# Mamba residual scaling moved from the Vector engine to the Scalar engine, with the TensorE window reordered

A Trainium2 kernel in raw Bass, reviewed for correctness before it was run.

## The reference

~~~python
import numpy as np
import jax
import jax.numpy as jnp
def _softmax(x, axis=-1):
    return jax.nn.softmax(x, axis=axis)
def _gelu(x):
    return jax.nn.gelu(x, approximate=True)
def _silu(x):
    return jax.nn.silu(x)
def _sigmoid(x):
    return jax.nn.sigmoid(x)
def _layernorm(x, axis=-1, eps=1e-05):
    m = jnp.mean(x, axis=axis, keepdims=True)
    v = jnp.var(x, axis=axis, keepdims=True)
    return (x - m) / jnp.sqrt(v + eps)
def _scatter_add(tgt, idx, src, axis=0):
    return tgt.at[idx].add(src)
def _segment_sum(src, seg, n):
    return jax.ops.segment_sum(src, seg, n)
kernel_name = 'mk_macaron_d1_jaxref_r8_c07d61'
def setup_inputs(seed: int=0):
    np.random.seed(seed)
    _w = jnp.asarray
    def _L0_attn_setup():
        import jax, jax.numpy as jnp
        import numpy as np
        D_MODEL, D_INNER, D_STATE, DT_RANK, D_CONV = (128, 256, 16, 64, 4)
        B, L = (2, 256)
        def _rmsnorm(x, w, eps=1e-05):
            return x * jax.lax.rsqrt(jnp.mean(x * x, axis=-1, keepdims=True) + eps) * w
        def _causal_depthwise_conv(x, conv_w, conv_b):
            K = conv_w.shape[1]
            xp = jnp.pad(x, ((0, 0), (K - 1, 0), (0, 0)))
            Lx = x.shape[1]
            out = conv_b
            for k in range(K):
                out = out + xp[:, k:k + Lx, :] * conv_w[:, k]
            return out
        def _selective_scan(x, delta, Bm, Cm, A):
            h0 = jnp.zeros((x.shape[0], A.shape[0], A.shape[1]), x.dtype)
            def step(h, inp):
                xt, dt, bt, ct = inp
                A_bar = jnp.exp(dt[..., None] * A)
                h = A_bar * h + (dt * xt)[..., None] * bt[:, None, :]
                y = jnp.einsum('ben,bn->be', h, ct)
                return (h, y)
            xs = tuple((jnp.swapaxes(a, 0, 1) for a in (x, delta, Bm, Cm)))
            _, ys = jax.lax.scan(step, h0, xs)
            return jnp.swapaxes(ys, 0, 1)
        key = jax.random.key(seed)
        ks = jax.random.split(key, 14)
        s = lambda k, shp, fan: jax.random.normal(k, shp, jnp.float32) / np.sqrt(fan)
        return {'resid': jax.random.normal(ks[0], (B, L, D_MODEL), jnp.float32), 'norm_w': jnp.ones((D_MODEL,), jnp.float32), 'skip_w': s(ks[1], (D_INNER, D_MODEL), D_MODEL), 'in_w': s(ks[2], (D_INNER, D_MODEL), D_MODEL), 'conv_w': s(ks[3], (D_INNER, D_CONV), D_CONV), 'conv_b': jnp.zeros((D_INNER,), jnp.float32), 'wd1': s(ks[4], (DT_RANK, D_INNER), D_INNER), 'wd2': s(ks[5], (D_INNER, DT_RANK), DT_RANK), 'wd2_b': jnp.zeros((D_INNER,), jnp.float32), 'wb': s(ks[6], (D_STATE, D_INNER), D_INNER), 'wc': s(ks[7], (D_STATE, D_INNER), D_INNER), 'A_log': jax.random.normal(ks[8], (D_INNER, D_STATE), jnp.float32), 'W_D': jnp.ones((D_INNER,), jnp.float32), 'out_w': s(ks[9], (D_MODEL, D_INNER), D_INNER)}
    _L0_attn_in = _L0_attn_setup()
    def _L0_ffn_setup():
        import jax, jax.numpy as jnp
        import numpy as np
        B, S, D, F, E = (1, 128, 128, 512, 8)
        EPS = 1e-05
        def _sublayer(xs, g, b, W1e, b1e, W2e, b2e):
            mu = jnp.mean(xs, axis=-1, keepdims=True)
            var = jnp.mean(jnp.square(xs - mu), axis=-1, keepdims=True)
            h = (xs - mu) * jax.lax.rsqrt(var + EPS) * g + b
            return xs + jax.nn.relu(h @ W1e.T + b1e) @ W2e.T + b2e
        key = jax.random.key(seed)
        ks = jax.random.split(key, 4)
        x = jax.random.normal(ks[0], (B, S, D), jnp.float32)
        centroids = jax.random.normal(ks[1], (E, D), jnp.float32) * 0.1
        gamma = jnp.ones((E, D), jnp.float32)
        beta = jnp.zeros((E, D), jnp.float32)
        W1 = jax.random.normal(ks[2], (E, F, D), jnp.float32) * 0.02
        b1 = jnp.zeros((E, F), jnp.float32)
        W2 = jax.random.normal(ks[3], (E, D, F), jnp.float32) * 0.02
        b2 = jnp.zeros((E, D), jnp.float32)
        return {'x': x, 'centroids': centroids, 'gamma': gamma, 'beta': beta, 'W1': W1, 'b1': b1, 'W2': W2, 'b2': b2}
    _L0_ffn_in = _L0_ffn_setup()
    _d = {'L0_attn_resid': _L0_attn_in['resid'], 'L0_attn_norm_w': _L0_attn_in['norm_w'], 'L0_attn_skip_w': _L0_attn_in['skip_w'], 'L0_attn_in_w': _L0_attn_in['in_w'], 'L0_attn_conv_w': _L0_attn_in['conv_w'], 'L0_attn_conv_b': _L0_attn_in['conv_b'], 'L0_attn_wd1': _L0_attn_in['wd1'], 'L0_attn_wd2': _L0_attn_in['wd2'], 'L0_attn_wd2_b': _L0_attn_in['wd2_b'], 'L0_attn_wb': _L0_attn_in['wb'], 'L0_attn_wc': _L0_attn_in['wc'], 'L0_attn_A_log': _L0_attn_in['A_log'], 'L0_attn_W_D': _L0_attn_in['W_D'], 'L0_attn_out_w': _L0_attn_in['out_w'], 'L0_ffn_centroids': _L0_ffn_in['centroids'], 'L0_ffn_gamma': _L0_ffn_in['gamma'], 'L0_ffn_beta': _L0_ffn_in['beta'], 'L0_ffn_W1': _L0_ffn_in['W1'], 'L0_ffn_b1': _L0_ffn_in['b1'], 'L0_ffn_W2': _L0_ffn_in['W2'], 'L0_ffn_b2': _L0_ffn_in['b2']}
    _x0 = _d['L0_attn_resid']
    _d['L0_attn_resid'] = jax.random.normal(jax.random.fold_in(jax.random.key(seed), 1), (4, 1024, 128), dtype=_x0.dtype)
    del _x0
    return _d
def reference(L0_attn_resid, L0_attn_norm_w, L0_attn_skip_w, L0_attn_in_w, L0_attn_conv_w, L0_attn_conv_b, L0_attn_wd1, L0_attn_wd2, L0_attn_wd2_b, L0_attn_wb, L0_attn_wc, L0_attn_A_log, L0_attn_W_D, L0_attn_out_w, L0_ffn_centroids, L0_ffn_gamma, L0_ffn_beta, L0_ffn_W1, L0_ffn_b1, L0_ffn_W2, L0_ffn_b2):
    def _L0_attn_ref(resid, norm_w, skip_w, in_w, conv_w, conv_b, wd1, wd2, wd2_b, wb, wc, A_log, W_D, out_w):
        import jax, jax.numpy as jnp
        import numpy as np
        D_MODEL, D_INNER, D_STATE, DT_RANK, D_CONV = (128, 256, 16, 64, 4)
        B, L = (2, 256)
        def _rmsnorm(x, w, eps=1e-05):
            return x * jax.lax.rsqrt(jnp.mean(x * x, axis=-1, keepdims=True) + eps) * w
        def _causal_depthwise_conv(x, conv_w, conv_b):
            K = conv_w.shape[1]
            xp = jnp.pad(x, ((0, 0), (K - 1, 0), (0, 0)))
            Lx = x.shape[1]
            out = conv_b
            for k in range(K):
                out = out + xp[:, k:k + Lx, :] * conv_w[:, k]
            return out
        def _selective_scan(x, delta, Bm, Cm, A):
            h0 = jnp.zeros((x.shape[0], A.shape[0], A.shape[1]), x.dtype)
            def step(h, inp):
                xt, dt, bt, ct = inp
                A_bar = jnp.exp(dt[..., None] * A)
                h = A_bar * h + (dt * xt)[..., None] * bt[:, None, :]
                y = jnp.einsum('ben,bn->be', h, ct)
                return (h, y)
            xs = tuple((jnp.swapaxes(a, 0, 1) for a in (x, delta, Bm, Cm)))
            _, ys = jax.lax.scan(step, h0, xs)
            return jnp.swapaxes(ys, 0, 1)
        x = _rmsnorm(resid, norm_w)
        skip = x @ skip_w.T
        x = x @ in_w.T
        x = _causal_depthwise_conv(x, conv_w, conv_b)
        x = jax.nn.silu(x)
        A = -jnp.exp(A_log)
        delta = jax.nn.softplus(x @ wd1.T @ wd2.T + wd2_b)
        Bm = x @ wb.T
        Cm = x @ wc.T
        y = _selective_scan(x, delta, Bm, Cm, A)
        y = y + x * W_D
        y = y * jax.nn.silu(skip)
        y = y @ out_w.T
        return resid + y
    def _L0_ffn_ref(x, centroids, gamma, beta, W1, b1, W2, b2):
        import jax, jax.numpy as jnp
        import numpy as np
        B, S, D, F, E = (1, 128, 128, 512, 8)
        EPS = 1e-05
        def _sublayer(xs, g, b, W1e, b1e, W2e, b2e):
            mu = jnp.mean(xs, axis=-1, keepdims=True)
            var = jnp.mean(jnp.square(xs - mu), axis=-1, keepdims=True)
            h = (xs - mu) * jax.lax.rsqrt(var + EPS) * g + b
            return xs + jax.nn.relu(h @ W1e.T + b1e) @ W2e.T + b2e
        feats = x.reshape(-1, x.shape[-1])
        scores = jax.lax.stop_gradient(feats @ centroids.T)
        expert = jnp.argmax(scores, axis=1)
        onehot = jax.nn.one_hot(expert, E, dtype=feats.dtype)
        alpha = jax.nn.sigmoid(jnp.sum(feats * centroids[expert], axis=-1, keepdims=True))
        ys = jax.vmap(_sublayer, in_axes=(None, 0, 0, 0, 0, 0, 0))(feats, gamma, beta, W1, b1, W2, b2)
        y = jnp.einsum('te,etd->td', onehot, ys)
        out = alpha * y + (1.0 - alpha) * feats
        return out.reshape(x.shape)
    x = L0_attn_resid
    x = x + 0.5 * _L0_ffn_ref(_layernorm(x, axis=-1), L0_ffn_centroids, L0_ffn_gamma, L0_ffn_beta, L0_ffn_W1, L0_ffn_b1, L0_ffn_W2, L0_ffn_b2)
    x = x + _L0_attn_ref(_layernorm(x, axis=-1), L0_attn_norm_w, L0_attn_skip_w, L0_attn_in_w, L0_attn_conv_w, L0_attn_conv_b, L0_attn_wd1, L0_attn_wd2, L0_attn_wd2_b, L0_attn_wb, L0_attn_wc, L0_attn_A_log, L0_attn_W_D, L0_attn_out_w)
    x = x + 0.5 * _L0_ffn_ref(_layernorm(x, axis=-1), L0_ffn_centroids, L0_ffn_gamma, L0_ffn_beta, L0_ffn_W1, L0_ffn_b1, L0_ffn_W2, L0_ffn_b2)
    return x
_drawn_inputs = setup_inputs
def setup_inputs(seed=0):
    import zlib
    import numpy as np
    out = dict(_drawn_inputs(seed))
    spreads = {'L0_attn_norm_w': (1.0, 0.2),
     'L0_attn_conv_b': (0.0, 0.1),
     'L0_attn_wd2_b': (0.0, 0.581),
     'L0_attn_W_D': (1.0, 0.2),
     'L0_ffn_gamma': (1.0, 0.6),
     'L0_ffn_beta': (0.0, 2.0),
     'L0_ffn_b1': (0.0, 0.625),
     'L0_ffn_b2': (0.0, 0.1)}
    factors = {}
    for name, (base, spread) in spreads.items():
        noise = np.random.default_rng([zlib.crc32(name.encode()), seed]).standard_normal(out[name].shape)
        drawn = base * np.exp(spread * noise) if base else spread * noise
        out[name] = jnp.asarray(drawn.astype(out[name].dtype))
    for name, factor in factors.items():
        out[name] = (out[name] * factor).astype(out[name].dtype)
    return out
~~~

## The kernel before

This version passed the check below.

Parts that the change does not touch are left out, as marked.

~~~python
from contextlib import ExitStack
import concourse.bass as bass
from concourse import mybir
ALU = mybir.AluOpType
ACT = mybir.ActivationFunctionType
F32 = mybir.dt.float32
BF16 = mybir.dt.bfloat16
I32 = mybir.dt.int32
AX = mybir.AxisListType.X
P = 128
D = 128
E = 8
F = 512
FC = F // P
TOK = 4096
NT = TOK // P
ST = NT + E - 1
WR = 3
XR = 12
YR = 12
AHEAD = 8
PK = F + FC * D + FC + 2 + D
O_W2, O_B1 = F, F + FC * D
O_G, O_B, O_B2 = O_B1 + FC, O_B1 + FC + 1, O_B1 + FC + 2
EPS = 1e-5
H2 = 2
NS = 16
R = 64
TAPS = 4
C = 512
CT = C // P
NCH = TOK // C
HIST = 4
LOOPS = (NCH - 4) // 2
U = 6
# ... lines 36 to 41 left out
def wait(eng, sem, value):
    if not isinstance(value, int) or value > 0:
        eng.wait_ge(sem, value)
def at(i, size, off=0, n=None):
    n = size if n is None else n
    v = lin(i, size, off)
    return slice(v, v + n) if isinstance(v, int) else bass.ds(v, n)
def uses(r, ring):
    return -(-(ST - r) // ring)
def build(nc, a, out):
    with ExitStack() as ctx:
        def sb(name, shape, dt=F32):
            return ctx.enter_context(nc.sbuf_tensor(name, shape, dt))
        def ps(name, shape):
            return ctx.enter_context(nc.psum_tensor(name, shape, F32))
        def sem(name):
            return ctx.enter_context(nc.semaphore(name))
        X = sb("X", [P, NT, D])
        wall = sb("wall", [P, E, PK])
        centT = sb("centT", [D, E])
        DA, HB, HC = 4 * H2 * C, 4 * H2 * C, 4 * H2 * C
        XHN, WCN, YSN, XSN = NT * D, WR * PK, YR * D, XR * D
# ... lines 64 to 129 left out
        out_wT = sb("out_wT", [P, H2, D])
        xr = sb("xr", [P, CT, D])
        xrT = sb("xrT", [D, 2, HIST + C])
        cst = sb("cst", [P, CT, 6])
        cmom = sb("cmom", [P, 4, CT])
        csm = sb("csm", [P, 11, CT])
        xc = sb("xc", [P, 2, H2, C])
        sg = sb("sg", [P, 2, H2, C])
# ... lines 138 to 167 left out
        rows_d = nc.dram_tensor("normed_rows", [TOK, D], F32, kind="Internal").ap()
        res_d = nc.dram_tensor("results", [TOK + ST * P, D], F32, kind="Internal").ap()
# ... lines 170 to 201 left out
        s_ra = sem("relu_act_done")
        s_rd = sem("relu_dve_done")
        s_y = sem("result_done")
        s_ys = sem("result_copied")
        s_yst = [sem(f"scattered{i}") for i in range(YR)]
        s_g = [sem(f"results_loaded{i}") for i in range(NT // 4)]
        s_x1 = sem("ffn_residual_added")
        s_out = sem("output_stored")
        s_cln = sem("m_variances_ready")
        s_cl = sem("m_logs_ready")
        s_cr = sem("m_rstd_ready")
        s_nb = sem("m_scale_bias_ready")
        s_xr = sem("m_normed_ready")
        s_u0 = sem("m_transposed")
        s_xrT = sem("m_normedT_copied")
        s_hist = sem("m_history_copied")
        s_conv = sem("m_conv_done")
        s_skip = sem("m_skip_done")
        s_xc = sem("m_x_ready")
        s_sg = sem("m_gate_ready")
        s_rbc = sem("m_dtrank_bc_done")
        s_dtc = sem("m_dtrank_copied")
        s_hi = sem("m_bc_high_part")
        s_split = sem("m_bc_split")
        s_zz = sem("m_dtarg_done")
        s_abs = sem("m_dtarg_abs")
        s_ex = sem("m_softplus_exp")
        s_sp = sem("m_softplus_log")
        s_rz = sem("m_dtarg_relu")
        s_dt = sem("m_dt_ready")
        s_u = sem("m_dtx_ready")
        s_b = sem("m_b_broadcast")
        s_c = sem("m_c_broadcast")
        s_cs = sem("m_c_copied")
        s_dA = sem("m_decay_ready")
        s_bu = sem("m_dtxb_ready")
        s_scan = sem("m_scanned")
        s_car = sem("m_carry_saved")
        s_hc = sem("m_hc_ready")
        s_acc = sem("m_summed")
        s_yg = sem("m_y_read")
        s_gate = sem("m_gated")
        s_o = sem("m_projected")
        s_x2 = sem("m_residual_added")
        s_own2 = sem("m_norm_chain")
        s_own3 = sem("m_split_chain")
        block = ctx.enter_context(nc.Block())
        @block.sync
        def _(sp):
            for g in range(NT // 4):
                sp.dma_start(X[:, 4 * g:4 * g + 4, :], x_v[:, 4 * g:4 * g + 4, :]).then_inc(s_x[g], 16)
            sp.dma_start(centT[:, :], a["centT"]).then_inc(s_cent, 16)
            for dst, src in ((par, "par"), (in_wT, "in_wT"), (skip_wT, "skip_wT"), (wd2T, "wd2T")):
                sp.dma_start(dst[:, :], a[src]).then_inc(s_par, 16)
            for dst, src in ((wrbcT, "wrbcT"), (out_wT, "out_wT")):
                sp.dma_start(dst[:, :, :], a[src]).then_inc(s_par, 16)
            sp.dma_start(cw[:, :, :], a["conv_wT"].partition_broadcast(P)).then_inc(s_par, 16)
            for f in range(2):
                for g in range(NT // 4):
                    sp.wait_ge(s_xh, NT * f + 4 * (g + 1))
                    sp.dma_start(rows_v[:, 4 * g:4 * g + 4, :], xh[:, 4 * g:4 * g + 4, :]).then_inc(s_rows, 16)
                if f == 0:
                    sp.dma_start(wall[:, :, 0:O_B2], a["experts"]).then_inc(s_w, 16)
                    sp.dma_start(wall[:, :, O_B2:PK], a["b2"].partition_broadcast(P)).then_inc(s_w, 16)
                for r in range(YR):
                    sp.wait_ge(s_yst[r], 16 * uses(r, YR) * (f + 1))
                for g in range(NT // 4):
                    sp.dma_start(back[:, 4 * g:4 * g + 4, :], res_v[:, 4 * g:4 * g + 4, :]).then_inc(s_g[g], 16)
            for g in range(NT // 4):
                sp.wait_ge(s_x1, NT + 4 * (g + 1))
                sp.dma_start(out_v[:, 4 * g:4 * g + 4, :], X[:, 4 * g:4 * g + 4, :]).then_inc(s_out, 16)
            sp.wait_ge(s_out, 16 * NT // 4)
        @block.gpsimd
        def _(pool):
            pool.memset(ident[:, :], 0.0).then_inc(s_pc, 1)
            pool.memset(upper[:, :], 0.0).then_inc(s_pc, 1)
            pool.memset(ones_b[:, :], 1.0).then_inc(s_pc, 1)
            pool.memset(ones_f[:, :], 1.0).then_inc(s_pc, 1)
            pool.memset(xrT[:, 0, 0:HIST], 0.0).then_inc(s_pc, 1)
            pool.wait_ge(s_pc, 5)
            pool.affine_select(out=ident[:, :], in_=ident[:, :], compare_op=ALU.not_equal, fill=1.0,
                               base=0, pattern=[[-1, P]], channel_multiplier=1).then_inc(s_pc, 1)
            pool.affine_select(out=upper[:, :], in_=upper[:, :], compare_op=ALU.is_ge, fill=1.0,
                               base=0, pattern=[[-1, P]], channel_multiplier=1).then_inc(s_pc, 1)
            pool.iota(desc[:, :], pattern=[[-1, E]], base=E, channel_multiplier=0,
                      allow_small_or_imprecise_dtypes=True).then_inc(s_pc, 1)
            for con, n, step, base, mult in ((jcon, ST, 1, 0, 0), (placecon, P, 1, 0, 0), (tcon, NT, 1, 0, 0),
                                             (pcon, 1, 0, 1, 1), (sparecon, ST, P, TOK + 1, 1)):
                pool.iota(con[:, :], pattern=[[step, n]], base=base, channel_multiplier=mult,
                          allow_small_or_imprecise_dtypes=True).then_inc(s_pc, 1)
            def route(f):
# ... lines 293 to 319 left out
            def window(g, par_, post, prep):
                for n in range(NS):
# ... lines 322 to 324 left out
                    pool.tensor_tensor(hc[:, n % 4], hb[:, n % 4],
                                       cs[:, n % 4].unsqueeze(1).broadcast_to([P, H2, C]),
                                       ALU.mult).then_inc(s_hc, 1)
                    if n == 3 and post is not None:
                        gate(post, 1 - par_)
                    if n == 13 and prep is not None:
                        dtx(prep, 1 - par_)
            route(0)
# ... lines 333 to 342 left out
        def _(act):
            nc.scalar.preload_act_table_set("natural_log_exp_and_others")
            def ffn(f):
                act.wait_ge(s_lnin, f + 1)
                nc.scalar.activation(lnl[:, :, :], lnin[:, :, :], ACT.Ln).then_inc(s_lnl, 1)
                act.wait_ge(s_lnl, f + 1)
                nc.scalar.activation(rst[:, :, :], lnl[:, :, :], ACT.Exp, scale=-0.5).then_inc(s_rst, 1)
                for g in range(NT // 4):
                    act.wait_ge(s_trA, NT // 4 * f + g + 1)
                    if g >= 2:
                        act.wait_ge(s_sc, NT // 4 * f + g - 1)
                    nc.scalar.activation(ftT[:, g % 2], tr_ps[g % 2][:, :], ACT.Copy).then_inc(s_ftT, 1)
                if f == 0:
                    act.wait_ge(s_par, 16 * 7)
                    nc.scalar.activation(expA[:, :], alog, ACT.Exp).then_inc(s_ea, 1)
                act.wait_ge(s_z, f + 1)
                nc.scalar.activation(eal[:, :], zal[:, :], ACT.Exp, scale=-1.0).then_inc(s_ez, 1)
                def tile(j, s):
                    wait(act, s_xt, lin(j, 1, ST * f + 1))
                    wait(act, s_wc, lin(j, 1, ST * f + 1))
                    wait(act, s_h, lin(j, 1, ST * f - 2))
                    nc.scalar.activation(xsT[:, s % WR], xt_ps[s % 2], ACT.Identity,
                                         scale=wcur[:, s % WR, O_G:O_G + 1],
                                         bias=wcur[:, s % WR, O_B:O_B + 1]).then_inc(s_xsT, 1)
                def relu(j, s):
                    wait(act, s_h, lin(j, 1, ST * f + 1))
                    wait(act, s_y, lin(j, 1, ST * f - 2))
                    for c in (0, 1):
                        nc.scalar.activation(hT[:, s % WR, c], ha_ps[s % 2][:, P * c:P * c + P], ACT.Relu,
                                             bias=wcur[:, s % WR, O_B1 + c:O_B1 + c + 1]).then_inc(s_ra, 1)
                tile(0, 0)
                for j in range(U):
                    tile(j + 1, j + 1)
                    relu(j, j)
                with act.Fori(1, ST // U) as i:
                    for s in range(U):
                        tile((i, U, s + 1), s + 1)
                        relu((i, U, s), s)
                for j in range(ST // U * U, ST):
                    if j + 1 < ST:
                        tile(j + 1, j + 1)
                    relu(j, j)
            def prep_norm(p):
                wait(act, s_cln, lin(p, 1, 1))
                nc.scalar.activation(csm[:, 2:4, :], csm[:, 0:2, :], ACT.Ln).then_inc(s_cl, 1)
                wait(act, s_cl, lin(p, 1, 1))
                nc.scalar.activation(csm[:, 4:6, :], csm[:, 2:4, :], ACT.Exp, scale=-0.5).then_inc(s_cr, 1)
            def prep_xr(p):
                wait(act, s_nb, lin(p, 1, 1))
                wait(act, s_u0, lin(p, 1, 0))
                for k in range(CT):
                    ins = nc.scalar.activation(xr[:, k, :], X[:, at(p, CT, k, 1), :].rearrange("p o d -> p (o d)"),
                                               ACT.Identity, scale=csm[:, 7, k:k + 1], bias=csm[:, 10, k:k + 1])
                ins.then_inc(s_xr, 1)
            def prep_xrT(p, q):
                wait(act, s_u0, lin(p, 1, 1))
                nc.scalar.activation(xrT[:, q, HIST:HIST + C], w_ps[0][:, :], ACT.Copy).then_inc(s_xrT, 1)
                if q == 1:
                    nc.scalar.activation(xrT[:, 1, 0:HIST], xrT[:, 0, C:C + HIST], ACT.Copy).then_inc(s_hist, 1)
            def prep_silu(p, q):
                for h in range(H2):
                    wait(act, s_conv, lin(p, 2, h + 1))
                    wait(act, s_yg, lin(p, 2, -2))
                    nc.scalar.activation(xc[:, q, h], w_ps[1 - h][:, :], ACT.Silu,
                                         bias=conv_b[:, h:h + 1]).then_inc(s_xc, 1)
                for h in range(H2):
                    wait(act, s_skip, lin(p, 2, h + 1))
                    wait(act, s_gate, lin(p, 1, -1))
                    nc.scalar.activation(sg[:, q, h], w_ps[1 - h][:, :], ACT.Silu).then_inc(s_sg, 1)
                nc.scalar.preload_act_table_set("natural_log_exp_and_others")
            def prep_rbc(p, q):
                wait(act, s_rbc, lin(p, 1, 1))
                wait(act, s_zz, lin(p, 2, 0))
                nc.scalar.activation(bcs[64:128, q], w_ps[0][64:128, :], ACT.Copy).then_inc(s_hi, 1)
                nc.scalar.activation(dtr[:, :], w_ps[0][0:R, :], ACT.Copy).then_inc(s_dtc, 1)
            def prep_softplus(p):
                for h in range(H2):
                    wait(act, s_zz, lin(p, 2, h + 1))
                    wait(act, s_dt, lin(p, 2, h - 1))
                    nc.scalar.activation(sp_t[:, h], w_ps[h][:, :], ACT.Abs,
                                         bias=wd2_b[:, h:h + 1]).then_inc(s_abs, 1)
                for h in range(H2):
                    wait(act, s_abs, lin(p, 2, h + 1))
                    nc.scalar.activation(sp_t[:, h], sp_t[:, h], ACT.Exp, scale=-1.0).then_inc(s_ex, 1)
                for h in range(H2):
                    wait(act, s_ex, lin(p, 2, h + 1))
                    nc.scalar.activation(sp_t[:, h], sp_t[:, h], ACT.Ln, bias=1.0).then_inc(s_sp, 1)
            def decay(g, q, n):
                if n == 0:
                    wait(act, s_dt, lin(g, 2, 2))
                wait(act, s_scan, lin(g, 2 * NS, 2 * (n - 4) + 2))
                for h in range(H2):
                    nc.scalar.activation(dA[:, n % 4, h], dt[:, q, h], ACT.Exp,
                                         scale=negA[:, h * NS + n:h * NS + n + 1]).then_inc(s_dA, 1)
            def copy_c(g, n):
                wait(act, s_c, lin(g, NS, n + 1))
                wait(act, s_hc, lin(g, NS, n - 3))
                nc.scalar.activation(cs[:, n % 4], c_ps[n % 2][:, :], ACT.Copy).then_inc(s_cs, 1)
            def early(a, q, n):
                if n == 8:
                    prep_norm(a)
                if n == 10:
                    prep_xr(a)
                if n == 12:
                    prep_xrT(a, q)
            def late(b, q, n):
                if n == 4:
                    prep_silu(b, q)
                if n == 6:
                    prep_rbc(b, q)
                if n == 11:
                    prep_softplus(b)
            def window(g, q, a, b):
                for n in range(NS):
                    if n + 2 < NS:
                        decay(g, q, n + 2)
                    elif b is not None:
                        decay(b, 1 - q, n + 2 - NS)
                    if n + 1 < NS:
                        copy_c(g, n + 1)
                    elif b is not None:
                        copy_c(b, 0)
                    if b is not None:
                        late(b, 1 - q, n)
                    if a is not None:
                        early(a, q, n)
            ffn(0)
            act.wait_ge(s_dc, 11)
            for n in range(NS):
                early(0, 0, n)
            for n in range(NS):
                late(0, 0, n)
                early(1, 1, n)
            decay(0, 0, 0)
            decay(0, 0, 1)
            copy_c(0, 0)
            window(0, 0, 2, 1)
            with act.Fori(0, LOOPS) as i:
                window((i, 2, 1), 1, (i, 2, 3), (i, 2, 2))
                window((i, 2, 2), 0, (i, 2, 4), (i, 2, 3))
            for g in range(2 * LOOPS + 1, NCH):
                window(g, g % 2, g + 2 if g + 2 < NCH else None, g + 1 if g + 1 < NCH else None)
            ffn(1)
        @block.tensor
        def _(pe):
            mm = nc.tensor.matmul
            def ffn(f):
                pe.wait_ge(s_pc, 13)
                if f == 0:
                    pe.wait_ge(s_cent, 16)
# ... lines 493 to 548 left out
            def p_transpose(p):
                wait(pe, s_xr, lin(p, 1, 1))
                wait(pe, s_rz, lin(p, 2, -1))
                wait(pe, s_abs, lin(p, 2, -1))
                for k in range(CT):
                    last = nc.tensor.transpose(w_ps[0][:, P * k:P * k + P], xr[:, k, :], ident[:, :])
                last.then_inc(s_u0, 1)
# ... lines 556 to 587 left out
            def bcast(g, q, n):
                if n == 0:
                    wait(pe, s_split, lin(g, 1, 1))
                wait(pe, s_bu, lin(g, NS, n - 1))
                mm(b_ps[n % 2][:, :], sel[:, n], bcs[:, q], start=True, stop=True).then_inc(s_b, 1)
                wait(pe, s_cs, lin(g, NS, n - 1))
                mm(c_ps[n % 2][:, :], sel[:, NS + n], bcs[:, q], start=True, stop=True).then_inc(s_c, 1)
            def summed(g, n):
                wait(pe, s_hc, lin(g, NS, n + 1))
                if n == 0:
                    wait(pe, s_yg, lin(g, 2, 0))
                for h in range(H2):
                    mm(acc_ps[h][:, :], ident[:, :], hc[:, n % 4, h], start=(n == 0), stop=(n == NS - 1),
                       ).then_inc(s_acc, 1)
            def project(o, tiles):
                if 0 in tiles:
                    wait(pe, s_gate, lin(o, 1, 1))
                for k in tiles:
                    for h in range(H2):
                        last = mm(w_ps[1][:, P * k:P * k + P], yg[:, h, P * k:P * k + P], out_wT[:, h],
                                  start=(h == 0), stop=(h == 1))
                if CT - 1 in tiles:
                    last.then_inc(s_o, 1)
            def early(a, q, n):
                if n == 12:
                    p_transpose(a)
                if n >= 12:
                    p_conv(a, q, 0, (n - 12,))
            def late(b, q, n):
                if n < 4:
                    p_conv(b, q, 1, (n,))
                if n == 4:
                    p_skip(b, q, 0)
                    p_skip(b, q, 1)
                if n in (5, 6):
                    p_rbc(b, q, n - 5)
                if n in (10, 11):
                    p_z(b, n - 10)
            def window(g, q, a, b, o):
                for n in range(NS):
                    if n + 1 < NS:
                        bcast(g, q, n + 1)
                    elif b is not None:
                        bcast(b, 1 - q, 0)
                    if b is not None:
                        late(b, 1 - q, n)
                    if n >= 2:
                        summed(g, n - 2)
                    elif o is not None:
                        summed(o, NS + n - 2)
                    if o is not None and n in (7, 8):
                        if b is None:
                            wait(pe, s_rz, lin(g, 2, 2))
                            wait(pe, s_abs, lin(g, 2, 2))
                        project(o, (0, 1) if n == 7 else (2, 3))
                    if a is not None:
                        early(a, q, n)
            ffn(0)
            pe.wait_ge(s_dc, 11)
            for n in range(NS):
                early(0, 0, n)
            for n in range(NS):
                late(0, 0, n)
                early(1, 1, n)
            bcast(0, 0, 0)
            window(0, 0, 2, 1, None)
            with pe.Fori(0, LOOPS) as i:
                window((i, 2, 1), 1, (i, 2, 3), (i, 2, 2), (i, 2, 0))
                window((i, 2, 2), 0, (i, 2, 4), (i, 2, 3), (i, 2, 1))
            for g in range(2 * LOOPS + 1, NCH):
                window(g, g % 2, g + 2 if g + 2 < NCH else None, g + 1 if g + 1 < NCH else None, g - 1)
            summed(NCH - 1, NS - 2)
            summed(NCH - 1, NS - 1)
            pe.wait_ge(s_x2, NCH - 1)
            project(NCH - 1, range(CT))
            ffn(1)
        @block.vector
        def _(dve):
            v = nc.vector
            chain = [0]
            def link(ins):
                chain[0] += 1
                ins.then_inc(own, 1)
                dve.wait_ge(own, chain[0])
            def bc(ap, axis, shape):
                return ap.unsqueeze(axis).broadcast_to(shape)
            v.memset(bcs[:, :, :], 0.0).then_inc(s_dc, 1)
            def consts():
                dve.wait_ge(s_pc, 13)
                link(v.tensor_reduce(rowsel[:, :], ident[:, :].rearrange("p (j n) -> p n j", j=4), AX, ALU.add))
                for k in range(4):
                    v.tensor_copy(sel[:, 8 * k:8 * k + 8, :],
                                  bc(rowsel[:, 8 * k:8 * k + 8], 2, [P, 8, P])).then_inc(s_dc, 1)
                dve.wait_ge(s_par, 16 * 7)
                dve.wait_ge(s_ea, 1)
# ... lines 683 to 687 left out
            def moments(st, m):
                half = D // 2
                v.tensor_tensor(m[:, 0], st[:, :, 1], st[:, :, 4], ALU.add)
                v.tensor_tensor(m[:, 1], st[:, :, 1], st[:, :, 4], ALU.subtract)
                yield v.tensor_tensor(m[:, 2], st[:, :, 2], st[:, :, 5], ALU.add)
                v.tensor_scalar(m[:, 0], m[:, 0], 0.5, None, ALU.mult)
# ... lines 694 to 697 left out
            def ffn(f):
# ... lines 699 to 712 left out
                for t in range(NT):
                    v.tensor_scalar(xh[:, t, :], X[:, t, :], mean[:, t:t + 1], r12[:, t:t + 1],
                                    ALU.subtract, ALU.mult).then_inc(s_xh, 1)
                link(v.tensor_scalar(xa[:, :], rst[:, 0], 0.5, None, ALU.mult))
                link(v.tensor_tensor(xb[:, :], xa[:, :], mean, ALU.mult))
# ... lines 718 to 734 left out
                link(v.tensor_reduce(small[:, 0], tot[:, :].rearrange("p (e t) -> p e t", t=NT), AX, ALU.add))
                link(v.tensor_tensor(small[:, 1], ends, small[:, 0], ALU.subtract))
                link(v.tensor_tensor(tmpB[:, :], tmpA[:, :], tot[:, :], ALU.subtract))
                link(v.tensor_scalar(nti[:, 0], small[:, 0], float(P - 1), None, ALU.add))
                link(v.tensor_scalar(nti[:, 1], nti[:, 0], P.bit_length() - 1, None, ALU.logical_shift_right))
                link(v.tensor_copy(small[:, 2], nti[:, 1]))
                link(v.tensor_tensor_scan(out=small[:, 3], data0=ones_f[:, 0:E], data1=small[:, 2], initial=0.0,
                                          op0=ALU.mult, op1=ALU.add))
                link(v.tensor_tensor(small[:, 4], small[:, 3], small[:, 2], ALU.subtract))
                link(v.scalar_tensor_tensor(out=small[:, 5], in0=small[:, 4], scalar=float(P), in1=small[:, 1],
                                            op0=ALU.mult, op1=ALU.subtract))
                link(v.tensor_tensor(tmpB[:, :], tmpB[:, :], rank_ps, ALU.add))
                pos = tmpB[:, :].rearrange("p (e t) -> p e t", t=NT)
# ... lines 748 to 773 left out
                v.tensor_scalar(gidx[:, :], inv_sb[:, 2], -1.0, 0.0, ALU.add, ALU.max).then_inc(s_idx, 1)
                dve.wait_ge(s_ez, f + 1)
                link(v.tensor_scalar(eal[:, :], eal[:, :], 1.0, None, ALU.add))
                link(v.reciprocal(eal[:, :], eal[:, :]))
                link(v.tensor_scalar(half_alpha[:, :], eal[:, :], 0.5, None, ALU.mult))
                for t in range(NT):
                    last = v.tensor_scalar(X[:, t, :], X[:, t, :], xa[:, t:t + 1], xb[:, t:t + 1],
                                           ALU.mult, ALU.subtract)
                link(last)
                if f == 0:
                    consts()
                    dve.wait_ge(s_w, 32)
                def fetch(j, s):
                    e = dve.value_load(tex[0:1, at(j, 1)], min_val=0, max_val=E - 1)
                    wait(dve, s_y, lin(j, 1, ST * f - 2))
                    wait(dve, s_ys, lin(j, 1, ST * f - 2))
                    v.tensor_copy(wcur[:, s, :], wall[:, bass.ds(e, 1), :].rearrange("p o w -> p (o w)")
                                  ).then_inc(s_wc, 1)
                def relu(j, s):
                    wait(dve, s_h, lin(j, 1, ST * f + 1))
                    wait(dve, s_y, lin(j, 1, ST * f - 2))
                    for c in (2, 3):
                        v.tensor_scalar(hT[:, s, c], hd_ps[j % 2][:, P * (c - 2):P * (c - 2) + P],
                                        wcur[:, s, O_B1 + c:O_B1 + c + 1], 0.0,
                                        ALU.add, ALU.max).then_inc(s_rd, 1)
                def result(j):
                    dve.wait_ge(s_y, ST * f + j + 1)
                    r = j % YR
                    wait(dve, s_yst[r], 16 * (uses(r, YR) * f + j // YR))
                    v.tensor_tensor(ys[:, r, :], y_ps[j % 2], wcur[:, j % WR, O_B2:PK], ALU.add).then_inc(s_ys, 1)
                fetch(0, 0)
                fetch(1, 1)
                for j in range(ST):
                    relu(j, j % WR)
                    if j >= 1:
                        result(j - 1)
                    if j + 2 < ST:
                        fetch(j + 2, (j + 2) % WR)
                result(ST - 1)
                for t in range(NT):
                    if t % 4 == 0:
                        dve.wait_ge(s_g[t // 4], 16 * (f + 1))
                    v.scalar_tensor_tensor(out=X[:, t, :], in0=back[:, t, :], scalar=half_alpha[:, t:t + 1],
                                           in1=X[:, t, :], op0=ALU.mult, op1=ALU.add).then_inc(s_x1, 1)
            KN = 11
            own2 = s_own2
            def early(a, q, n):
                if n == 3:
                    for k in range(CT):
                        last = v.bn_stats(cst[:, k, :], X[:, at(a, CT, k, 1), :].rearrange("p o d -> p (o d)"))
                    step(last, a, 1)
                if n == 4:
                    for k, part in enumerate(moments(cst, cmom)):
                        step(part, a, 2 + k)
                if n == 5:
                    step(v.tensor_scalar(csm[:, 0], cmom[:, 3], EPS, None, ALU.add), a, 5)
                    step(v.reciprocal(csm[:, 6], csm[:, 0]), a, 6)
                if n == 6:
                    step(v.tensor_tensor(csm[:, 7], cmom[:, 3], csm[:, 6], ALU.mult), a, 7)
                    v.tensor_scalar(csm[:, 1], csm[:, 7], EPS, None, ALU.add).then_inc(s_cln, 1)
                if n == 9:
                    wait(dve, s_cr, lin(a, 1, 1))
                    step(v.tensor_tensor(csm[:, 7], csm[:, 4], csm[:, 5], ALU.mult), a, 8)
                    step(v.tensor_tensor(csm[:, 8], csm[:, 4], cmom[:, 0], ALU.mult), a, 9)
                    step(v.tensor_scalar(csm[:, 9], csm[:, 4], 1.0, None, ALU.add), a, 10)
                    v.scalar_tensor_tensor(out=csm[:, 10], in0=csm[:, 7], scalar=-1.0, in1=cmom[:, 0],
                                           op0=ALU.mult, op1=ALU.mult).then_inc(s_nb, 1)
                if n == 13:
                    wait(dve, s_xr, lin(a, 1, 1))
                    for k in range(CT):
                        xk = X[:, at(a, CT, k, 1), :].rearrange("p o d -> p (o d)")
                        ins = v.tensor_scalar(xk, xk, csm[:, 9, k:k + 1], csm[:, 8, k:k + 1],
                                              ALU.mult, ALU.subtract)
                    step(ins, a, 11)
            def late(b, q, n):
                if n in (7, 8, 9):
                    prep_split(b, q, n - 7)
                if n in (11, 12, 13):
                    prep_dt(b, q, n - 11)
            def step(ins, p, k):
                ins.then_inc(own2, 1)
                wait(dve, own2, lin(p, KN, k))
            def prep_split(p, q, k):
                mid = slice(96, 128)
                if k == 0:
                    wait(dve, s_hi, lin(p, 1, 1))
                    wait(dve, s_dtc, lin(p, 1, 1))
                    step3(v.tensor_tensor(bcr[mid, :], w_ps[0][mid, :], bcs[mid, q], ALU.subtract), p, 1)
                elif k == 1:
                    step3(v.tensor_copy(bcs[mid, q], bcr[mid, :]), p, 2)
                else:
                    v.tensor_tensor(bcs[0:32, q], bcr[mid, :], bcs[mid, q], ALU.subtract).then_inc(s_split, 1)
            def step3(ins, p, k):
                ins.then_inc(s_own3, 1)
                wait(dve, s_own3, lin(p, 2, k))
            def prep_dt(p, q, k):
                if k == 0:
                    for h in range(H2):
                        wait(dve, s_abs, lin(p, 2, h + 1))
                        v.tensor_scalar(dt[:, q, h], w_ps[h][:, :], wd2_b[:, h:h + 1], 0.0,
                                        ALU.add, ALU.max).then_inc(s_rz, 1)
                else:
                    h = k - 1
                    wait(dve, s_sp, lin(p, 2, h + 1))
                    wait(dve, s_rz, lin(p, 2, h + 1))
                    v.tensor_tensor(dt[:, q, h], dt[:, q, h], sp_t[:, h], ALU.add).then_inc(s_dt, 1)
            def dtxb(g, q, n):
                if n == 0:
                    wait(dve, s_u, lin(g, 1, 1))
                wait(dve, s_b, lin(g, NS, n + 1))
                wait(dve, s_scan, lin(g, 2 * NS, 2 * (n - 2) + 2))
                v.tensor_tensor(bu[:, n % 2], u[:, q], bc(b_ps[n % 2][:, :], 1, [P, H2, C]),
                                ALU.mult).then_inc(s_bu, 1)
            def save_carry(g, n):
                wait(dve, s_scan, lin(g, 2 * NS, 2 * n + 2))
                v.tensor_copy(carry[:, n, :], hb[:, n % 4, :, C - 1]).then_inc(s_car, 1)
            def scan(g, q, n):
                wait(dve, s_dA, lin(g, 2 * NS, 2 * n + 2))
                wait(dve, s_bu, lin(g, NS, n + 1))
                wait(dve, s_hc, lin(g, NS, n - 3))
                if q == 1:
                    if n == 0:
                        wait(dve, s_car, lin(g, NS // 2, NS // 2))
                for h in range(H2):
                    v.tensor_tensor_scan(out=hb[:, n % 4, h], data0=dA[:, n % 4, h], data1=bu[:, n % 2, h],
                                         initial=0.0 if q == 0 else carry[:, n, h:h + 1],
                                         op0=ALU.mult, op1=ALU.add).then_inc(s_scan, 1)
            def post_read(o, q):
                wait(dve, s_gate, lin(o, 1, 0))
                wait(dve, s_o, lin(o, 1, 0))
                wait(dve, s_acc, lin(o, 2 * NS, 2 * NS))
                for h in range(H2):
                    v.scalar_tensor_tensor(out=yg[:, h], in0=xc[:, q, h], scalar=w_D[:, h:h + 1],
                                           in1=acc_ps[h][:, :], op0=ALU.mult, op1=ALU.add).then_inc(s_yg, 1)
            def post_add(o):
                wait(dve, s_o, lin(o, 1, 1))
                xk = X[:, at(o, CT), :]
                v.tensor_tensor(xk, xk, w_ps[1][:, :].rearrange("p (t d) -> p t d", d=D), ALU.add).then_inc(s_x2, 1)
            def window(g, q, a, b, o):
                for n in range(NS):
                    if q == 0 and n >= 1:
                        save_carry(g, n - 1)
                    if n == 2 and o is not None:
                        post_read(o, 1 - q)
                    if n + 1 < NS:
                        dtxb(g, q, n + 1)
                    elif b is not None:
                        dtxb(b, 1 - q, 0)
                    scan(g, q, n)
                    if b is not None:
                        late(b, 1 - q, n)
                    if a is not None:
                        early(a, q, n)
                    if n == 9 and o is not None:
                        post_add(o)
                if q == 0:
                    save_carry(g, NS - 1)
            ffn(0)
            dve.wait_ge(s_x1, NT)
            for n in range(NS):
                early(0, 0, n)
            for n in range(NS):
                late(0, 0, n)
                early(1, 1, n)
            dtxb(0, 0, 0)
            window(0, 0, 2, 1, None)
            with dve.Fori(0, LOOPS) as i:
                window((i, 2, 1), 1, (i, 2, 3), (i, 2, 2), (i, 2, 0))
                window((i, 2, 2), 0, (i, 2, 4), (i, 2, 3), (i, 2, 1))
            for g in range(2 * LOOPS + 1, NCH):
                window(g, g % 2, g + 2 if g + 2 < NCH else None, g + 1 if g + 1 < NCH else None, g - 1)
            post_read(NCH - 1, 1)
            post_add(NCH - 1)
            dve.wait_ge(s_x2, NCH)
            ffn(1)
def kernel(**inputs):
    import numpy as np
    import concourse.bacc as bacc
    from concourse.bass_utils import run_bass_kernel_spmd as run
    i = {k: np.asarray(x) for k, x in inputs.items()}
    m = {k[len("L0_attn_"):]: x for k, x in i.items() if k.startswith("L0_attn_")}
# ... lines 955 to 979 left out
    aps = {k: nc.dram_tensor("in_" + k, x.shape, mybir.dt.float32, kind="ExternalInput").ap() for k, x in arrays.items()}
    out = nc.dram_tensor("out_y", (4096, 128), mybir.dt.float32, kind="ExternalOutput").ap()
# ... lines 982 to 985 left out
~~~

## The change

The change takes the in-place update of X to `x*(1+rstd) - rstd*mean` off the busy Vector engine. The Scalar engine now does it as an Identity activation in `prep_res`, with `csm[:, 9]` as scale and a negated `csm[:, 8]` as bias. A new semaphore `s_res` tells `post_add` that the scaled residual is in place, and the norm chain shrinks from 11 to 10 steps per chunk. On TensorE, each window trip now issues the accumulation of `hc` ahead of the next chunk's preparation, so finished products leave the ring sooner.

~~~diff
--- before.py
+++ after.py
@@ -242,8 +242,9 @@
         s_yg = sem("m_y_read")
         s_gate = sem("m_gated")
         s_o = sem("m_projected")
         s_x2 = sem("m_residual_added")
+        s_res = sem("m_residual_scaled")
         s_own2 = sem("m_norm_chain")
         s_own3 = sem("m_split_chain")
         block = ctx.enter_context(nc.Block())
         @block.sync
@@ -393,8 +394,13 @@
                 for k in range(CT):
                     ins = nc.scalar.activation(xr[:, k, :], X[:, at(p, CT, k, 1), :].rearrange("p o d -> p (o d)"),
                                                ACT.Identity, scale=csm[:, 7, k:k + 1], bias=csm[:, 10, k:k + 1])
                 ins.then_inc(s_xr, 1)
+            def prep_res(p):
+                for k in range(CT):
+                    xk = X[:, at(p, CT, k, 1), :].rearrange("p o d -> p (o d)")
+                    ins = nc.scalar.activation(xk, xk, ACT.Identity, scale=csm[:, 9, k:k + 1], bias=csm[:, 8, k:k + 1])
+                ins.then_inc(s_res, 1)
             def prep_xrT(p, q):
                 wait(act, s_u0, lin(p, 1, 1))
                 nc.scalar.activation(xrT[:, q, HIST:HIST + C], w_ps[0][:, :], ACT.Copy).then_inc(s_xrT, 1)
                 if q == 1:
@@ -444,8 +450,10 @@
                 if n == 10:
                     prep_xr(a)
                 if n == 12:
                     prep_xrT(a, q)
+                if n == 13:
+                    prep_res(a)
             def late(b, q, n):
                 if n == 4:
                     prep_silu(b, q)
                 if n == 6:
@@ -628,14 +636,14 @@
                     if n + 1 < NS:
                         bcast(g, q, n + 1)
                     elif b is not None:
                         bcast(b, 1 - q, 0)
-                    if b is not None:
-                        late(b, 1 - q, n)
                     if n >= 2:
                         summed(g, n - 2)
                     elif o is not None:
                         summed(o, NS + n - 2)
+                    if b is not None:
+                        late(b, 1 - q, n)
                     if o is not None and n in (7, 8):
                         if b is None:
                             wait(pe, s_rz, lin(g, 2, 2))
                             wait(pe, s_abs, lin(g, 2, 2))
@@ -814,9 +822,9 @@
                     if t % 4 == 0:
                         dve.wait_ge(s_g[t // 4], 16 * (f + 1))
                     v.scalar_tensor_tensor(out=X[:, t, :], in0=back[:, t, :], scalar=half_alpha[:, t:t + 1],
                                            in1=X[:, t, :], op0=ALU.mult, op1=ALU.add).then_inc(s_x1, 1)
-            KN = 11
+            KN = 10
             own2 = s_own2
             def early(a, q, n):
                 if n == 3:
                     for k in range(CT):
@@ -833,19 +841,13 @@
                     v.tensor_scalar(csm[:, 1], csm[:, 7], EPS, None, ALU.add).then_inc(s_cln, 1)
                 if n == 9:
                     wait(dve, s_cr, lin(a, 1, 1))
                     step(v.tensor_tensor(csm[:, 7], csm[:, 4], csm[:, 5], ALU.mult), a, 8)
-                    step(v.tensor_tensor(csm[:, 8], csm[:, 4], cmom[:, 0], ALU.mult), a, 9)
+                    step(v.scalar_tensor_tensor(out=csm[:, 8], in0=csm[:, 4], scalar=-1.0, in1=cmom[:, 0],
+                                                op0=ALU.mult, op1=ALU.mult), a, 9)
                     step(v.tensor_scalar(csm[:, 9], csm[:, 4], 1.0, None, ALU.add), a, 10)
                     v.scalar_tensor_tensor(out=csm[:, 10], in0=csm[:, 7], scalar=-1.0, in1=cmom[:, 0],
                                            op0=ALU.mult, op1=ALU.mult).then_inc(s_nb, 1)
-                if n == 13:
-                    wait(dve, s_xr, lin(a, 1, 1))
-                    for k in range(CT):
-                        xk = X[:, at(a, CT, k, 1), :].rearrange("p o d -> p (o d)")
-                        ins = v.tensor_scalar(xk, xk, csm[:, 9, k:k + 1], csm[:, 8, k:k + 1],
-                                              ALU.mult, ALU.subtract)
-                    step(ins, a, 11)
             def late(b, q, n):
                 if n in (7, 8, 9):
                     prep_split(b, q, n - 7)
                 if n in (11, 12, 13):
@@ -906,8 +908,9 @@
                     v.scalar_tensor_tensor(out=yg[:, h], in0=xc[:, q, h], scalar=w_D[:, h:h + 1],
                                            in1=acc_ps[h][:, :], op0=ALU.mult, op1=ALU.add).then_inc(s_yg, 1)
             def post_add(o):
                 wait(dve, s_o, lin(o, 1, 1))
+                wait(dve, s_res, lin(o, 1, 1))
                 xk = X[:, at(o, CT), :]
                 v.tensor_tensor(xk, xk, w_ps[1][:, :].rearrange("p (t d) -> p t d", d=D), ALU.add).then_inc(s_x2, 1)
             def window(g, q, a, b, o):
                 for n in range(NS):
~~~

## The check

The check is the build for the chip, then a run in the instruction-level simulator with its race detector on. The run must end, and the outputs must be finite and agree with the reference within bounds. The ways it can end:

A. it passes
B. a data race: two accesses to the same memory (SBUF, PSUM or DRAM) that nothing orders, a PSUM bank conflict among them
C. a semaphore race: a wait that different increments can meet, or an increment or clear that is not ordered with a wait and can change what the wait sees
D. deadlock or hang: instructions wait on each other for ever, whether the build finds the cycle, the simulator stops, or the run times out
E. NaN or inf turns up in an output or on the way
F. wrong values: finite, but they differ from the reference by more than the check allows
G. a read of memory that was never written or still holds another tile's data, or an access out of bounds
H. the build refuses the kernel: no space, an operand or instruction that the hardware rules do not allow, or a check of the builder such as low-precision accumulation
I. the chip stops the program with an error

## The review, before the run

**`csm` row 7, written by DVE and read by ACT (least trusted).** DVE writes `csm[:, 7]` twice per chunk. At n == 6 it is a temporary (`cmom[:, 3] * csm[:, 6]`), and at n == 9 it is the scale for `prep_xr`. ACT reads it there through `scale=csm[:, 7, k:k + 1]`, after `s_nb`.

The next chunk's n == 6 write must follow that read. In the old code DVE ran `wait(dve, s_xr, lin(a, 1, 1))` at n == 13, which gave this order. The change deletes that wait together with the scaling.

*Steady state.* ACT runs `prep_xr(a)` in trip 10 and `decay(g, q, 13)` in trip 11. DVE's `scan(g, q, 13)` waits for that decay through `s_dA`. ACT completes in order, so the read is finished before DVE reaches n == 6 of the next window. This case is safe.

*Prologue.* DVE runs `early(0, 0, n)` for all n, then `late(0, 0, n); early(1, 1, n)`. No `scan` runs here. After `early(0)` at n == 9 raises `s_nb` to 1, DVE does the following:
- n = 10 to 15 of chunk 0: nothing.
- n = 0 to 6 of the second loop: `late` is empty until n == 7.
- n = 3, 4, 5 of chunk 1: waits on `own2` for 11, then 12 to 14, then 15 and 16. Only DVE raises `own2`.
- n = 6: it writes `csm[:, 7]`, which is chain step 17.

Between `s_nb` and this write DVE waits on nothing from ACT. The last ACT signal it has seen is `s_cr` = 1, from `prep_norm(0)`, which precedes `prep_xr(0)`. ACT's four reads in `prep_xr(0)` and DVE's write for chunk 1 are therefore unordered. If DVE wins, chunk 0 is normalised with the wrong scale.

**`csm` rows 8, 9 and 10.** DVE rewrites them at n == 9 after `s_cr` for that chunk. ACT raises `s_cr` in `prep_norm(a+1)`, after `prep_res(a)` in program order, so they are safe in the prologue too. Rows 0 and 1 are covered by the previous `s_cr`.

**Inputs of `prep_res`.** Rows 8 and 9 are chained by `own2` before the instruction that raises `s_nb`, and ACT waits on `s_nb` in `prep_xr`. This is safe.

**X.** `bn_stats` reads precede `s_nb`. The `prep_xr` reads precede the `prep_res` writes, because `prep_xrT` first waits on `s_u0`, which PE raises after `s_xr`. `post_add` waits `s_res` at o+1, and `prep_res` raises it once per chunk, eight in all. `ffn(1)` on DVE waits `s_x2` at 8. This is safe.

**Chain counts.** The steps are 1, three from `moments`, 5, 6, 7, 8, 9 and 10. That is ten per chunk and matches `KN = 10`.

**Numerics.** `x*(1+rstd) + (-rstd*mean)` equals the old multiply and subtract. `csm[:, 10]` does not use row 8. Identity is already used by `prep_xr`.

**PE order and deadlock.** `summed(g, n-2)` needs the scan of trip n-2, `copy_c` of ACT trip n-3 and the Pool product. The values it needs come from earlier trips. DVE trip 11 needs PE `late` at n = 11, which now follows `summed(g, 9)`, and that needs only DVE trip 9. The `s_yg` wait of `summed(g, 0)` is met by DVE trip 2, after `summed(o, 15)` at PE n = 1. No cycle is found.

**PSUM.** `summed` uses `acc_ps` and `late` uses `w_ps`. `late` still precedes `project` in each trip, so the order of uses of `w_ps[1]` is unchanged.

**Shapes.** The `at(p, CT, k, 1)` slices and `[P, 1]` scalars match those already used in `prep_xr`.

Chances: A 7%, B 86%, C 1%, D 2%, E 0.5%, F 2%, G 0.5%, H 1%, I 0%.

Forecast: B

## The result

The version failed with a data race.

~~~text
RaceCondition: Single-core race (core 0)
WRITE(csm) without proper synchronization with prior op READ(csm) which is Activation instruction #132, but this WRITE is only synchronized with Activation instructions through #131.
Prior Instruction I-1548 : ACT Activation wait:S[m_scale_bias_ready]>=1 out=[dt.float32@xr_set:[[512, 128], [1, 128]]] in=[dt.float32@X_set:[[4096, 128], [1, 128]], dt.float32@csm_set+40:[[44, 128], [1, 1]], dt.float32@csm_set+28:[[44, 128], [1, 1]], 0] func=ActivationFunctionType.Identity 
Current Instruction I-6858 : DVE TensorTensor wait:S[m_norm_chain]>=16 out=[dt.float32@csm_set+28:[[44, 128], [1, 4]]] in=[dt.float32@cmom_set+12:[[16, 128], [1, 4]], dt.float32@csm_set+24:[[44, 128], [1, 4]]] op=AluOpType.mult  update:S[m_norm_chain]++1
~~~

## The repair

A later version passed the same check. Against the failing version:

~~~diff
--- before.py
+++ after.py
@@ -828,18 +828,19 @@
             def early(a, q, n):
                 if n == 3:
                     for k in range(CT):
                         last = v.bn_stats(cst[:, k, :], X[:, at(a, CT, k, 1), :].rearrange("p o d -> p (o d)"))
                     step(last, a, 1)
                 if n == 4:
                     for k, part in enumerate(moments(cst, cmom)):
                         step(part, a, 2 + k)
                 if n == 5:
+                    wait(dve, s_res, lin(a, 1, 0))
                     step(v.tensor_scalar(csm[:, 0], cmom[:, 3], EPS, None, ALU.add), a, 5)
                     step(v.reciprocal(csm[:, 6], csm[:, 0]), a, 6)
                 if n == 6:
                     step(v.tensor_tensor(csm[:, 7], cmom[:, 3], csm[:, 6], ALU.mult), a, 7)
                     v.tensor_scalar(csm[:, 1], csm[:, 7], EPS, None, ALU.add).then_inc(s_cln, 1)
                 if n == 9:
                     wait(dve, s_cr, lin(a, 1, 1))
                     step(v.tensor_tensor(csm[:, 7], csm[:, 4], csm[:, 5], ALU.mult), a, 8)
                     step(v.scalar_tensor_tensor(out=csm[:, 8], in0=csm[:, 4], scalar=-1.0, in1=cmom[:, 0],
~~~

## Why

**The fault.** The change deletes the n == 13 block of DVE's `early`. With it goes `wait(dve, s_xr, lin(a, 1, 1))`. That wait guarded the X update that moved to ACT. It also ordered a second pair that stayed behind: ACT's read of `csm[:, 7]` in `prep_xr` and DVE's next write of `csm[:, 7]` at n == 6.

**Reading the message.** `csm` is `[P, 11, CT]` with CT = 4, so a partition holds 44 elements.
- Offset 28 is row 7 and offset 40 is row 10.
- The prior instruction waits for `m_scale_bias_ready` at 1 and reads offsets 40 and 28, each one element wide. It is the k = 0 activation of `prep_xr(0)`.
- The current instruction writes offset 28, four wide, from `cmom` row 3 and `csm` row 6. That is the n == 6 product.
- Its wait for `m_norm_chain` at 16 is `lin(1, KN, 6)` = 10 + 6, left by step 6 of chunk 1. So it belongs to chunk 1, in the second loop of the prologue.

**Order of events.**
1. In the first prologue loop, DVE at n == 9 waits for `s_cr` at 1, then writes rows 7, 8, 9 and 10 and raises `s_nb` to 1.
2. ACT may now run the four reads of `prep_xr(0)`. Its wait on `s_u0` has value 0 and is skipped.
3. DVE has nothing left in that loop. In the second loop `late(0, 0, n)` does nothing on DVE before n == 7.
4. `early(1, 1, n)` at n = 3, 4 and 5 waits only on `own2`, which DVE itself raises. At n == 6 it writes row 7.

The last ACT event that DVE has seen is the Exp of `prep_norm(0)`, which raises `s_cr`. The next activation in ACT's code is the first of `prep_xr(0)`. This fits "only synchronized with Activation instructions through #131" against a read at #132.

The fault is confined to this hand-over from chunk 0 to chunk 1. Before any later n == 6 write, DVE has passed scans that wait on `s_dA` from decays that ACT issues after the relevant `prep_xr`.

**The repair.** One line is added, at n == 5: `wait(dve, s_res, lin(a, 1, 0))`. For chunk 1 it waits for `s_res` at 1. ACT raises that on the last activation of `prep_res(0)`, which follows `prep_xr(0)` in ACT's program order. The row 7 reads are therefore finished before n == 6. For chunk 0 the value is 0 and `wait` emits nothing.

This cures the fault: the write now really follows the read. It adds no cycle. `prep_res(0)` needs `prep_xrT(0)`, which needs PE's transpose of chunk 0, and none of these waits for DVE work in the second loop. In later windows the wait is already met when DVE reaches it, through the same `s_dA` chain.

The wait asks for more than the race needs. A wait on `s_xr` at `lin(a, 1, 0)` just before the n == 6 write should also order the pair; not run.

The repair leaves the rest of the change as it was: `prep_res`, the negated row 8, `KN = 10`, the wait in `post_add` and the new PE order. Since the repaired version passed, none of them fails this check.

**Not settled.** The message names the k = 0 read as the prior op; it does not say whether the write overtook any of the other three reads of `prep_xr(0)` in simulated time. No output values of the failing version are shown.

## On a chip

It can do harm on a chip, because ACT and DVE run as independent processors and only a semaphore orders them (the Trainium skill, "Trainium Architecture — The Big Picture"). If DVE's chunk 1 product landed first, some of the four tiles of chunk 0 would be normalised with the temporary of chunk 1 as scale, giving finite wrong values and no error. Whether the timing would make that happen is shown by nothing here.

## The review in hindsight

The forecast was right, and it named the pair that the tool later reported. The deciding step was to ask what else the deleted wait ordered: "The change deletes that wait together with the scaling." It then tested the steady state and the prologue separately. The windows are covered by `s_dA`, but in the prologue "No `scan` runs here", so nothing from ACT stands between `s_nb` and the n == 6 write.

Its numbers match the message. It placed the write at chain step 17, which is the increment after the wait for 16. It named `s_cr` = 1 as the last ACT signal seen, which fits the report's #131 and #132. Its closed points on X, rows 8 to 10, the chain count and PE order are consistent with the repaired version, which kept all of them and passed.

## What to carry to other kernels

When work moves from one engine to another, list every pair of accesses that the deleted waits ordered, not only the buffer the moved instruction used. For a small scratch row that is used twice per chunk, check that some wait orders each read by another engine before the next rewrite. Check the prologue apart from the steady loop: here the window's scans and decays supplied an order by accident that the prologue lacked. A repair may reuse a later semaphore of the reading engine, as here. Check that the increment sits on an engine instruction that completes after the read: program order alone does not show this, since an increment on a trailing nop can fire while earlier work is still in flight (the Trainium skill, "PSUM — Partial Sum Buffer").
